# A change to a kernel

A Trainium2 kernel in raw Bass. Each change is traced through the code before it is run; then its result is given, and at the end why.

## The inputs

The reference program's inputs, by name, type and shape:

~~~text
L0_attn_hidden_states: float32 [16, 256, 128]
L0_attn_Wq: float32 [128, 128]
L0_attn_Wk: float32 [128, 128]
L0_attn_Wv: float32 [128, 128]
L0_attn_conv_q: float32 [128, 4]
L0_attn_conv_k: float32 [128, 4]
L0_attn_conv_v: float32 [128, 4]
L0_attn_Wb: float32 [4, 128]
L0_attn_Wmix: float32 [4, 128]
L0_attn_norm_w: float32 [32]
L0_attn_Wo: float32 [128, 128]
L0_ffn_Wq: float32 [128, 128]
L0_ffn_bq: float32 [128]
L0_ffn_Wk: float32 [128, 128]
L0_ffn_bk: float32 [128]
L0_ffn_Wv: float32 [128, 128]
L0_ffn_bv: float32 [128]
L0_ffn_Wo: float32 [128, 128]
L0_ffn_bo: float32 [128]
L0_ffn_gW: float32 [128, 8]
L0_ffn_gb: float32 [8]
L0_ffn_W1: float32 [8, 128, 256]
L0_ffn_b1: float32 [8, 256]
L0_ffn_W2: float32 [8, 256, 128]
L0_ffn_b2: float32 [8, 128]
L0_ffn_ln1_g: float32 [128]
L0_ffn_ln1_b: float32 [128]
L0_ffn_ln2_g: float32 [128]
L0_ffn_ln2_b: float32 [128]
L1_attn_w_in: float32 [128, 512]
L1_attn_conv_w: float32 [256, 1, 4]
L1_attn_conv_b: float32 [256]
L1_attn_w_B: float32 [256, 16]
L1_attn_w_C: float32 [16, 256]
L1_attn_w_out: float32 [256, 128]
L1_ffn_Wg: float32 [8, 128]
L1_ffn_W1: float32 [8, 256, 128]
L1_ffn_W2: float32 [8, 128, 256]
L1_ffn_W3: float32 [8, 256, 128]
L2_attn_w1: float32 [128, 128]
L2_attn_w2: float32 [128, 128]
L2_attn_v: float32 [128, 1]
L2_ffn_centroids: float32 [8, 128]
L2_ffn_ln_g: float32 [128]
L2_ffn_ln_b: float32 [128]
L2_ffn_w1: float32 [8, 128, 512]
L2_ffn_b1: float32 [8, 512]
L2_ffn_w2: float32 [8, 512, 128]
L2_ffn_b2: float32 [8, 128]
L3_attn_pos_embed: float32 [4, 256, 128]
L3_attn_W_Q: float32 [16, 128, 64]
L3_attn_b_Q: float32 [16, 64]
L3_attn_W_K: float32 [16, 128, 64]
L3_attn_b_K: float32 [16, 64]
L3_attn_W_V: float32 [16, 128, 64]
L3_attn_b_V: float32 [16, 64]
L3_attn_W_O: float32 [16, 64, 128]
L3_attn_b_O: float32 [128]
L3_ffn_gate_w: float32 [6, 128]
L3_ffn_gate_b: float32 [6]
L3_ffn_ew1: float32 [6, 128, 128]
L3_ffn_ew2: float32 [6, 128, 128]
L3_ffn_ew3: float32 [6, 128, 128]
L3_ffn_fc1: float32 [128, 128]
L3_ffn_fc2: float32 [128, 128]
L3_ffn_fc3: float32 [128, 128]
~~~

## The kernel

This version passes the check below. Parts that the changes do not touch are left out, as marked.

~~~python
from contextlib import ExitStack, contextmanager
import concourse.bass as bass
import numpy as np
from concourse import mybir
F32 = mybir.dt.float32
BF16 = mybir.dt.bfloat16
I32 = mybir.dt.int32
ALU = mybir.AluOpType
ACT = mybir.ActivationFunctionType
AX = mybir.AxisListType
P = 128
D = 128
BATCH = 16
SEQ = 256
TOK = BATCH * SEQ
BLK = TOK // P
GB = 4
GT = GB * P
GRP = TOK // GT
# ... lines 20 to 24 left out
        step = ctx.enter_context(nc.Fori(0, steps)) if steps > 1 else 0
# ... lines 26 to 35 left out
class Chain:
    def __init__(self, engine, sem):
        self.engine, self.sem, self.count = engine, sem, 0
    def __call__(self, instruction):
        self.count += 1
        instruction.then_inc(self.sem, 1)
        self.engine.wait_ge(self.sem, self.count)
class Memory:
    def __init__(self, nc, ctx):
        self.nc, self.ctx = nc, ctx
    def sb(self, name, shape, dt=F32):
        return self.ctx.enter_context(self.nc.sbuf_tensor(name, shape, dt))
    def psum(self, name, shape, dt=F32):
        return self.ctx.enter_context(self.nc.psum_tensor(name, shape, dt))
# ... lines 50 to 102 left out
WINDOW = 16
# ... lines 104 to 107 left out
        self.ident = mem.sb("ident", [P, P])
        self.ones = mem.sb("ones", [P, P])
        self.triu = mem.sb("triu", [P, P])
# ... lines 111 to 117 left out
        self.xnt = mem.sb("xn_ch", [P, TOK])
# ... lines 119 to 125 left out
        mem = Memory(nc, ctx)
        self.c, self.src, self.dst, self.dst_ch, self.gain, self.shift = c, src, dst, dst_ch, gain, shift
        self.combined, self.router, self.ready, self.banks = combined, router, ready, banks
        self.gate = mem.sb(name + "_gate", [P, 3, GB, D]) if combined else None
# ... lines 130 to 132 left out
        self.bias = mem.sb(name + "_bias", [P, GRP, GB])
# ... lines 134 to 180 left out
        y, spread = self.out(g), [P, GB, D]
# ... lines 182 to 263 left out
WAYS = 16
EXPONENT = 0x7F800000
GONE = 1e30
def experts(nc, c, st, name, src_ch, w_tok, n_exp, chunks, func, w1, w2, b1=None, w3=None, b2=None, residual=None, ready=(), spent=(),
            closing=None, late=(), out=None, fetch=(), fetched=None):
# ... lines 269 to 274 left out
        mem = Memory(nc, ctx)
# ... lines 276 to 281 left out
        py = [mem.psum(f"{name}_py{k}", [P, GB, D]) for k in range(2)]
# ... lines 283 to 470 left out
def top_two(nc, c, st, name, logits, gate_b, n_exp, w_tok, softmax, ready=()):
    with ExitStack() as ctx:
        mem = Memory(nc, ctx)
# ... lines 474 to 477 left out
        wide = [P, BLK, n_exp]
# ... lines 479 to 522 left out
CHUNK = 32
HEADS = 4
HD = 32
CPB = P // CHUNK
MATS = BLK * HEADS * CPB
NSEQ = GT // SEQ
# ... lines 529 to 544 left out
    TAPS = 4
# ... lines 546 to 552 left out
        mem = Memory(nc, ctx)
# ... lines 554 to 559 left out
        gate = mem.sb("gp_gate", [P, CH * SG, 2 * HEADS])
# ... lines 561 to 690 left out
def recur(nc, c, st, m, w_o, norm_w, inv, eps, fetch, fetched):
    with ExitStack() as ctx:
        mem = Memory(nc, ctx)
# ... lines 694 to 701 left out
        state = mem.sb("gr_state", [P, CPB, SG, P])
# ... lines 703 to 706 left out
        py = mem.psum("gr_py", [P, SG, P])
# ... lines 708 to 714 left out
        with phase(nc, names) as (block, _, sems):
# ... lines 716 to 838 left out
            def _(act):
# ... lines 840 to 854 left out
                def save_back(t):
                    act.wait_ge(back_ready, t + 1)
                    act.activation(by_seq[:, :, t, :], py[:, :, :].rearrange("p g (j i) -> p (g j) i", i=CHUNK), ACT.Copy,
                                   scale=norm_w[:, 0:1]).then_inc(back_saved, 1)
# ... lines 859 to 877 left out
            def _(dve):
                link = Chain(dve, dve_step)
                spread = [P, SG, P]
                by_head = lambda t: t.rearrange("p g (h x) -> p g h x", h=HEADS)
                wide = [P, SG, HEADS, HD]
# ... lines 883 to 904 left out
                def scale(t):
# ... lines 906 to 926 left out
            def _(pool):
                by_head = lambda t: t.rearrange("p g (h x) -> p g h x", h=HEADS)
                wide = [P, SG, HEADS, HD]
                def prepare(t):
# ... lines 931 to 938 left out
                    pool.tensor_tensor(by_head(v_rest[:, t % 3, :, :]), by_head(v_tok[:, t % 2, :, :]),
                                       m.v_keep[:, t, :, :].unsqueeze(3).to_broadcast(wide), ALU.mult).then_inc(in_ready, 1)
# ... lines 941 to 945 left out
        with phase(nc, names) as (block, _, (out_ready, out_saved_act, out_saved_dve)):
# ... lines 947 to 955 left out
            def _(act):
                for n in range(0, 8, 2):
                    act.wait_ge(out_ready, n + 1)
                    act.activation(st.s[:, 4 * n:4 * n + 4, :], banks[n][:, :, :], ACT.Copy).then_inc(out_saved_act, 1)
# ... lines 960 to 988 left out
def layers01(nc, c, st, a, landed):
    E, F = 8, 256
    U = E * F // P
    with ExitStack() as ctx:
        mem = Memory(nc, ctx)
# ... lines 994 to 1000 left out
        heads_fetched, ffn_fetched, x_fetched = (ctx.enter_context(nc.semaphore("l0_" + n))
                                                 for n in ("heads_fetched", "ffn_fetched", "x_fetched"))
        with ExitStack() as inner:
            mem = Memory(nc, inner)
            w3 = mem.sb("l0_w_qkv", [P, 3, P])
            taps = mem.sb("l0_taps", [P, 3, 4 * P])
# ... lines 1007 to 1026 left out
            ffn = [(gw[:, :], a["L0_ffn_gW"]), (gb[:, :], a["L0_ffn_gb"]), (norms[:, 0, :], a["L0_ffn_ln1_g"]),
# ... lines 1028 to 1030 left out
        INNER, STATES, TAPS = 256, 16, 4
        PARTS = INNER // P
        E1, H1 = 8, 256
        mem = Memory(nc, ctx)
        next_gw = mem.sb("l1f_gw", [P, E1])
# ... lines 1036 to 1048 stand in the diff
            mem = Memory(nc, inner)
            w_tok = mem.sb("l0f_w_tok", [P, BLK, E])
# ... lines 1051 to 1062 left out
        mem = Memory(nc, ctx)
# ... lines 1064 to 1066 left out
        ffn = [(w1[:, :, :], a["L1_ffn_W1"]), (w3[:, :, :], a["L1_ffn_W3"]), (w2[:, :, :], a["L1_ffn_W2"])]
        sent = nc.dram_tensor("l1x_sent", (TOK, D), F32, kind="Internal").ap()
# ... lines 1069 to 1075 stand in the diff
    HEADS, HD, ROW = 16, 8, 32
    QUADS = HEADS // 4
# ... lines 1078 to 1107 left out
    with ExitStack() as ctx:
        mem = Memory(nc, ctx)
# ... lines 1110 to 1125 left out
        with phase(nc, names, spent=[fetched]) as (block, _, sems):
# ... lines 1127 to 1142 left out
            def _(pool):
# ... lines 1144 to 1149 left out
                wide = [P, CPB, CHUNK, CHUNK]
# ... lines 1151 to 1249 left out
            def _(act):
                act.wait_ge(fetched, count)
                def save_q(n):
# ... lines 1253 to 1256 left out
                    act.activation(q[:, (n // QUADS) % 2, s, :], px[:, 0, :], ACT.Identity, bias=bq[:, s:s + 1]).then_inc(q_saved, 1)
                def exp(n):
# ... lines 1259 to 1262 left out
                    act.activation(prob[:, (n // 2) % 2, pair, :, :].rearrange("p g t s -> p g (t s)"),
                                   pst[:, :, :, :].rearrange("p g t s -> p g (t s)"), ACT.Exp, scale=SCALE).then_inc(exp_ready, 1)
                def save_z(n):
                    act.wait_ge(pz_ready, z_turn["pv", n] + 1)
                    act.activation(z[:, n % 2, :], pz[:, 0, :], ACT.Copy).then_inc(pz_free, 1)
# ... lines 1268 to 1271 left out
                def save_flip(b):
                    act.wait_ge(pz_ready, z_turn["flip", b] + 1)
                    act.activation(zt[:, :], pz[:, 0, :], ACT.Identity, bias=bv[:, 0:1]).then_inc(pz_free, 1)
# ... lines 1275 to 1289 left out
            def _(dve):
# ... lines 1291 to 1298 left out
                def highest(m):
# ... lines 1300 to 1304 left out
                    dve.tensor_reduce(to, ps[m % 2][:, :, :, :], AX.X, ALU.max, negate=True).then_inc(max_ready, 1)
# ... lines 1306 to 1338 left out
                        if what == "out":
                            add_out(n)
# ... lines 1341 to 1368 stand in the diff
        base = mem.sb("l1c_base", [P, E, T])
        thr = mem.sb("l1c_thr", [P, E, T])
        reached = mem.sb("l1c_reached", [P, E, T, BLK])
        part = mem.sb("l1c_part", [P, E, T])
        over = mem.sb("l1c_over", [P, E, T])
        kept = mem.sb("l1c_kept", [P, E])
# ... lines 1375 to 1393 stand in the diff
            def _(sp):
                for to, what in fetch:
                    sp.dma_start(to, what).then_inc(fetched, 16)
                sp.dma_start(sent.rearrange("(b p) d -> p b d", p=P), st.xn[:, :, :]).then_inc(kept_in_dram, 16)
                sp.dma_start(made.rearrange("(b p) d -> p b d", p=P), c.zero[:, 0:1, 0:D].to_broadcast([P, BLK, D])).then_inc(kept_in_dram, 16)
                sp.wait_ge(kept_in_dram, 32)
# ... lines 1400 to 1447 stand in the diff
                        for n in range(CH):
# ... lines 1449 to 1457 stand in the diff
                    pe.matmul(p_count[:, 0:E], c.ones[:, :], part[:, :, 0], start=True, stop=True)
                    pe.wait_ge(tie_ready, 1)
                    pe.matmul(p_before, c.ones[:, :], seen[:, :, :], start=True, stop=False)
                    pe.matmul(p_before, behind[:, :], tie[:, :, :], start=False, stop=True).then_inc(before_ready, 1)
                def first_places():
                    pe.wait_ge(lane_ready, 1)
                    pe.matmul(p_count[:, 0:E], c.triu[:, :], kept[:, :], start=True, stop=True).then_inc(first_ready, 1)
# ... lines 1465 to 1579 stand in the diff
                    if n + 1 < ROUNDS:
# ... lines 1581 to 1586 stand in the diff
                    if n + 1 < ROUNDS:
                        dve.scalar_tensor_tensor(thr[:, :, :], kept[:, :].unsqueeze(2).to_broadcast(rows), width[:, n:n + 1], base[:, :, :],
                                                 ALU.mult, ALU.add)
                    step(dve.scalar_tensor_tensor(low[:, :], kept[:, :], width[:, n:n + 1], low[:, :], ALU.mult, ALU.add))
                def find_ties():
                    step(dve.tensor_tensor(tie[:, :, :], score[:, :, :], low[:, :].unsqueeze(2).to_broadcast(spread), ALU.is_ge))
                    step(dve.tensor_scalar(low[:, :], low[:, :], width[:, ROUNDS - 1:ROUNDS], None, ALU.add))
# ... lines 1594 to 1600 stand in the diff
                    room = reached[:, :, 0, :]
                    dve.wait_ge(before_ready, 1)
                    step(dve.tensor_scalar(need[:, :], p_count[:, 0:E], -1.0, float(COUNT), ALU.mult, ALU.add))
                    step(dve.tensor_tensor(room, p_before, need[:, :].unsqueeze(2).to_broadcast(spread), ALU.is_lt))
                    step(dve.tensor_tensor(room, room, tie[:, :, :], ALU.mult))
                    step(dve.tensor_tensor(chosen[:, :, :], chosen[:, :, :], room, ALU.add))
# ... lines 1607 to 1618 stand in the diff
                    step(dve.tensor_scalar(seen[:, :, :], seen[:, :, :], -1.0, None, ALU.add))
                    step(dve.tensor_scalar(r.high[:, :, :], seen[:, :, :], float(P), None, ALU.is_ge))
                    for n in range(2, GB):
# ... lines 1622 to 1669 stand in the diff
        self.quarter = mem.sb("l1x_quarter", [P, GB])
# ... lines 1671 to 1673 left out
        self.piece = mem.sb("l1x_piece", [P, n_exp, BLK, 3], BF16)
def gathered_experts(nc, c, st, r, sent, made, E, chunks, w1, w3, w2, ready, landed, spent):
    V = 5
    with ExitStack() as ctx:
        mem = Memory(nc, ctx)
# ... lines 1679 to 1684 left out
        rows = mem.sb("l1x_rows", [P, E, GB, D])
# ... lines 1686 to 1693 left out
        py = mem.psum("l1x_py", [P, GB, D])
# ... lines 1695 to 1697 left out
        with phase(nc, gathers + names, spent=spent) as (block, _, sems):
# ... lines 1699 to 1728 left out
            def _(pe):
# ... lines 1730 to 1752 left out
                def down(e):
# ... lines 1754 to 1760 left out
                    ins.then_inc(y_ready, 1)
# ... lines 1762 to 1783 left out
            def _(dve):
                dve.wait_ge(*ready)
                link = Chain(dve, dve_step)
                def build(e):
                    if e >= 2:
                        dve.wait_ge(listed, e - 1)
                    wide = [P, BLK, GB]
# ... lines 1791 to 1810 left out
                def gate(u):
                    e, f = u // chunks, u % chunks
                    dve.wait_ge(act_ready, u + 1)
                    dve.wait_ge(h3_ready, u + 1)
                    if f == 0 and e >= 2:
                        dve.wait_ge(y_ready, e - 1)
                    dve.tensor_tensor(hidden[:, e % 2, f, :], ph3[u % 2][:, :], act_out[:, u % 2, :], ALU.mult).then_inc(hidden_ready, 1)
# ... lines 1818 to 1842 left out
def layer2_mix_and_choose(nc, c, st, band, w1, w2, v, ready, scores, chosen, slot, src_tok, sent, n_exp, count, spent):
# ... lines 1844 to 1849 left out
    PER = 8
    LEAD = 2
    TURNS = n_exp - 1
    ROUNDS = PER - 2
    T = WAYS - 1
    with ExitStack() as ctx:
        mem = Memory(nc, ctx)
        v_place = mem.sb("l2_v_place", [P, CHUNKS, WIDE])
        pick = mem.sb("l2_pick", [P, CHUNKS, KG])
        padded = mem.sb("l2_padded", [P, 2, WINDOW - 1 + SEQ])
        q = mem.sb("l2_q", [P, 2, SEQ])
        th = mem.sb("l2_tanh", [P, 2, WINDOW, SEQ])
        score = mem.sb("l2_score", [P, 2, SEQ])
# ... lines 1863 to 1871 left out
        biggest = mem.sb("l2c_biggest", [P, 1])
        bound = mem.sb("l2c_bound", [P, 1])
        index = mem.sb("l2c_index", [P, T])
        width = mem.sb("l2c_width", [P, ROUNDS])
        offsets = mem.sb("l2c_offsets", [P, ROUNDS, T])
        low = mem.sb("l2c_low", [P, 1])
        base = mem.sb("l2c_base", [P, T])
        thr = mem.sb("l2c_thr", [P, T])
        reached = mem.sb("l2c_reached", [P, T, BLK])
# ... lines 1881 to 1884 left out
        before = mem.sb("l2c_before", [P, BLK + 1])
        one = mem.sb("l2c_one", [P, n_exp * BLK])
        need = mem.sb("l2c_need", [P, 1])
# ... lines 1888 to 1891 left out
        p_count = mem.psum("l2c_count", [P, 4 * P])
# ... lines 1893 to 1925 left out
                def project(b):
                    if b >= 2:
                        pe.wait_ge(pq_saved, 2 * (b - 1))
                    x = st.xnt[:, b * SEQ:(b + 1) * SEQ]
                    pe.matmul(pp[b % 2][:, 0, :], w2[:, :], x, start=True, stop=True)
                    pe.matmul(pp[b % 2][:, 1, :], w1[:, :], x, start=True, stop=True).then_inc(proj_ready, 1)
# ... lines 1932 to 1963 left out
                def count_over(m, n):
                    e, s = divmod(CHUNKS * (m - LEAD) + n, PER)
                    if not 0 <= e < TURNS:
                        return
                    if s < ROUNDS:
                        pe.wait_ge(part_ready, (ROUNDS + 1) * e + s + 1)
                        pe.matmul(p_count[:, 0:T], c.ones[:, :], part[:, :], start=True, stop=True).then_inc(count_ready, 1)
                    elif s == ROUNDS:
                        pe.wait_ge(part_ready, (ROUNDS + 1) * (e + 1))
                        pe.matmul(p_count[:, 0:1], c.ones[:, :], part[:, 0:1], start=True, stop=True).then_inc(count_ready, 1)
                        pe.wait_ge(tie_ready, e + 1)
                        pe.matmul(p_before, c.ones[:, :], before[:, 0:BLK], start=True, stop=False)
                        pe.matmul(p_before, c.triu[:, :], tie[:, :], start=False, stop=True).then_inc(before_ready, 1)
# ... lines 1977 to 2021 left out
                def save_out(b):
                    act.wait_ge(out_ready, b + 1)
                    act.activation(st.s[:, 2 * b:2 * b + 2, :], po[:, :, :], ACT.Copy).then_inc(out_saved, 1)
# ... lines 2025 to 2078 left out
                def shift(g):
                    dve.wait_ge(score_turned, SET * (g + 1))
                    link(dve.tensor_reduce(small[:, :], pw[:, :, :], AX.X, ALU.max))
                    dve.tensor_tensor(prob[:, 2 * SET * g:2 * SET * (g + 1), :], pw[:, :, :],
                                      small[:, :].unsqueeze(2).to_broadcast([P, 2 * SET, WINDOW]), ALU.subtract).then_inc(shifted, 1)
                def share(g):
                    some = prob[:, 2 * SET * g:2 * SET * (g + 1), :]
                    dve.wait_ge(exp_ready, g + 1)
                    link(dve.tensor_reduce(small[:, :], some, AX.X, ALU.add))
                    link(dve.reciprocal(small[:, :], small[:, :]))
                    dve.tensor_tensor(some, some, small[:, :].unsqueeze(2).to_broadcast([P, 2 * SET, WINDOW]), ALU.mult)\
                       .then_inc(weight_ready, 1)
# ... lines 2091 to 2135 left out
                def count_back(e, s):
                    if s < ROUNDS:
                        dve.wait_ge(count_ready, (ROUNDS + 1) * e + s + 1)
                        step(dve.tensor_scalar(over[:, :], p_count[:, 0:T], count - 0.5, None, ALU.is_ge, ALU.add, accum_out=kept[:, :]))
                        if s + 1 < ROUNDS:
                            dve.scalar_tensor_tensor(thr[:, :], kept[:, 0:1].to_broadcast([P, T]), width[:, s:s + 1], base[:, :],
                                                     ALU.mult, ALU.add)
                        step(dve.scalar_tensor_tensor(low[:, :], kept[:, :], width[:, s:s + 1], low[:, :], ALU.mult, ALU.add))
# ... lines 2144 to 2186 left out
def layers23(nc, c, st, a, out, landed):
    E, F = 8, 512
# ... lines 2189 to 2191 left out
    with ExitStack() as ctx:
        mem = Memory(nc, ctx)
# ... lines 2194 to 2198 left out
        fetched, ffn_fetched = (ctx.enter_context(nc.semaphore("l2_" + n)) for n in ("fetched", "ffn_fetched"))
# ... lines 2200 to 2224 left out
        NEXT, HEADS, HD = 6, 16, 64
        PAIRS = HEADS // 2
        mem = Memory(nc, ctx)
# ... lines 2228 to 2231 left out
        next_fetched, next_ffn_fetched = (ctx.enter_context(nc.semaphore("l3_" + n)) for n in ("fetched", "ffn_fetched"))
# ... lines 2233 to 2253 left out
        mem = Memory(nc, ctx)
# ... lines 2255 to 2258 left out
def layer3_attention(nc, c, st, w, ready, fetch, fetched, spent):
    HEADS, HD = 16, 64
# ... lines 2261 to 2275 left out
        mem = Memory(nc, ctx)
# ... lines 2277 to 2418 left out
                def save_z(g):
                    b, n = g // PAIRS, g % PAIRS
                    act.wait_ge(z_ready, g + 1)
                    if b >= 2 and n == 0:
                        act.wait_ge(job_ready, turn_of["out", b - 2, 0] + 1)
                    act.activation(z[:, b % 2, n, :], pz[:, 0:SEQ], ACT.Identity, bias=bv[:, n:n + 1]).then_inc(z_saved, 1)
# ... lines 2425 to 2491 left out
        mem = Memory(nc, ctx)
        made = nc.dram_tensor("l2x_made", (TOK, D), F32, kind="Internal").ap()
        rows = mem.sb("l2x_rows", [P, BLK, D])
# ... lines 2495 to 2500 left out
        py = [inner.enter_context(nc.psum_tensor(f"l2x_py{n}", [P, GB, D], F32)) for n in range(2)]
# ... lines 2502 to 2630 left out
CH = SEQ // CHUNK
SG = BATCH // CPB
def gated_stack(nc, a, out):
    with ExitStack() as ctx:
        mem = Memory(nc, ctx)
        c, st = Constants(mem), State(mem)
# ... lines 2637 to 2642 left out
def rows(b, n=128):
# ... lines 2644 to 2722 left out
~~~

## The check

Each version is built for the chip and then run in the instruction-level simulator with its race detector on. The run must end, and the outputs must be finite and agree with the reference within bounds. A version can fail by a data race, a semaphore race, a deadlock, NaN or inf, wrong values, a read of memory that it has not written, or a refusal by the build. The simulator fills memory that was never written with NaN and refuses most reads of bytes that still belong to an earlier tile.

## Change 1, to the kernel above

~~~diff
--- before.py
+++ after.py
@@ -1036,13 +1036,16 @@
         score = mem.sb("l1f_score", [P, E1, BLK])
         next_fetched, next_ffn_fetched = (ctx.enter_context(nc.semaphore("l1_" + n)) for n in ("fetched", "ffn_fetched"))
         w_in = mem.sb("l1_w_in", [P, 2 * PARTS, P])
-        conv_w = mem.sb("l1_conv_w", [P, PARTS, TAPS])
+        taps = mem.sb("l1_taps", [P, P, PARTS, TAPS])
         conv_b = mem.sb("l1_conv_b", [P, PARTS])
-        w_b = mem.sb("l1_w_b", [P, PARTS, STATES])
-        w_c = mem.sb("l1_w_c", [STATES, PARTS, P])
+        w_b = mem.sb("l1_w_b", [P, PARTS, 2 * STATES])
+        w_c = mem.sb("l1_w_c", [3 * STATES, PARTS, P])
         w_out = mem.sb("l1_w_out", [P, PARTS, D])
-        next_fetch = [(next_gw[:, :], a["L1_ffn_Wg"]), (w_in[:, :, :], a["L1_attn_w_in"]), (conv_w[:, :, :], a["L1_attn_conv_w"]),
-                      (conv_b[:, :], a["L1_attn_conv_b"]), (w_b[:, :, :], a["L1_attn_w_B"]), (w_c[:, :, :], a["L1_attn_w_C"]),
+        next_fetch = [(next_gw[:, :], a["L1_ffn_Wg"]), (w_in[:, :, :], a["L1_attn_w_in"]),
+                      (taps[:, :, :, :].rearrange("p c n k -> p (c n k)"),
+                       a["L1_attn_conv_w"].rearrange("c n k -> (c n k)").unsqueeze(0).to_broadcast([P, INNER * TAPS])),
+                      (conv_b[:, :], a["L1_attn_conv_b"]), (w_b[:, :, 0:STATES], a["L1_attn_w_B"]),
+                      (w_c[0:STATES, :, :], a["L1_attn_w_C"]), (w_c[2 * STATES:, :, :], a["L1_attn_w_C"]),
                       (w_out[:, :, :], a["L1_attn_w_out"])]
         next_ready = (next_fetched, 16 * len(next_fetch))
         with ExitStack() as inner:
@@ -1069,7 +1072,7 @@
         made = nc.dram_tensor("l1x_made", (TOK, D), F32, kind="Internal").ap()
         r = Routes(mem, E1)
         chosen = mem.sb("l1f_chosen", [P, E1, BLK])
-        layer1_mix_and_choose(nc, c, st, (w_in, conv_w, conv_b, w_b, w_c, w_out), next_ready, ffn, next_ffn_fetched, [next_fetched],
+        layer1_mix_and_choose(nc, c, st, (w_in, taps, conv_b, w_b, w_c, w_out), next_ready, ffn, next_ffn_fetched, [next_fetched],
                               score, chosen, r, sent, made)
         gathered_experts(nc, c, st, r, sent, made, E1, H1 // P, w1, w3, w2, (next_ffn_fetched, 16 * len(ffn)), landed, [next_ffn_fetched])
 def attention16(nc, c, st, m, h, inv, eps, at, fetched, count):
@@ -1341,28 +1344,35 @@
 def layer1_mix_and_choose(nc, c, st, w, ready, fetch, fetched, spent, score, chosen, r, sent, made):
     INNER, STATES, TAPS = 256, 16, 4
     CH = INNER // P
-    PAD = TAPS - 1
     NSEQ = GT // SEQ
+    ROWS = 32
     E, T, ROUNDS = 8, 3, 12
     COUNT = TOK // E
     with ExitStack() as ctx:
         mem = Memory(nc, ctx)
-        w_in, conv_w, conv_b, w_b, w_c, w_out = w
-        padded = mem.sb("l1_padded", [P, 2, CH, NSEQ, PAD + SEQ])
-        conv = mem.sb("l1_conv", [P, 2, CH, NSEQ, SEQ])
-        zs = mem.sb("l1_zs", [P, 3, CH, GT])
-        decay = mem.sb("l1_decay", [STATES, SEQ])
-        drive = mem.sb("l1_drive", [STATES, 2, NSEQ, SEQ])
-        state = mem.sb("l1_state", [STATES, 2, NSEQ, SEQ])
+        w_in, taps, conv_b, w_b, w_c, w_out = w
+        w_x = mem.sb("l1_w_x", [P, CH, TAPS, P])
+        xc = mem.sb("l1_xc", [P, 2, CH, NSEQ, SEQ])
+        zs = mem.sb("l1_zs", [P, 2, CH, GT])
+        decay = mem.sb("l1_decay", [NSEQ * ROWS, SEQ])
+        drive = mem.sb("l1_drive", [NSEQ * ROWS, 2, SEQ])
+        state = mem.sb("l1_state", [NSEQ * ROWS, 2, SEQ])
         yz = mem.sb("l1_yz", [P, 2, CH, GT])
-        p_in = [mem.psum(f"l1_p_in{n}", [P, NSEQ, SEQ]) for n in range(2 * CH)]
-        p_b = mem.psum("l1_p_b", [STATES, NSEQ, SEQ])
-        p_y = mem.psum("l1_p_y", [P, GT])
+        p_x = [mem.psum(f"l1_p_x{n}", [P, NSEQ, SEQ]) for n in range(CH)]
+        p_z = mem.psum("l1_p_z", [P, GT])
+        p_b = mem.psum("l1_p_b", [NSEQ * ROWS, SEQ])
+        p_y = [mem.psum(f"l1_p_y{s}", [P, CH, SEQ]) for s in range(NSEQ)]
         p_count = mem.psum("l1c_count", [P, 4 * P])
         p_before = p_count[:, 2 * P:2 * P + E * BLK].rearrange("p (e b) -> p e b", e=E)
-        biggest = mem.sb("l1c_biggest", [P, 1])
-        bound = mem.sb("l1c_bound", [P, 1])
+        p_o = mem.psum("l1_p_o", [P, GB, D])
+        own = mem.sb("l1c_own", [P, E + 1])
+        top = mem.sb("l1c_top", [E + 1, 1])
+        diagonal = mem.sb("l1c_diagonal", [E + 1, E + 1])
+        tops = mem.sb("l1c_tops", [P, E + 1])
+        bound = tops[:, E:E + 1]
+        expo = mem.sb("l1s_expo", [P, E, BLK])
         index = mem.sb("l1c_index", [P, T])
+        unit = mem.sb("l1c_unit", [P, ROUNDS])
         width = mem.sb("l1c_width", [P, ROUNDS])
         offsets = mem.sb("l1c_offsets", [P, ROUNDS, T])
         low = mem.sb("l1c_low", [P, E])
@@ -1375,19 +1385,16 @@
         tie = mem.sb("l1c_tie", [P, E, BLK])
         seen = mem.sb("l1c_seen", [P, E, BLK])
         need = mem.sb("l1c_need", [P, E])
-        best = mem.sb("l1s_best", [P, E])
-        top = mem.sb("l1s_top", [P, E])
         fresh = mem.sb("l1s_fresh", [P, E, BLK])
         behind = mem.sb("l1s_behind", [P, P])
-        p_o = mem.psum("l1_p_o", [P, GB, D])
-        names = ["l1_" + n for n in ("set", "in_ready", "x_saved", "tap_ready", "z_saved", "dve_step", "conv_ready", "xc_ready",
+        names = ["l1_" + n for n in ("set", "taps_ready", "x_ready", "z_ready", "z_saved", "xc_ready",
                                      "b_ready", "drive_ready", "state_ready", "y_ready", "yz_ready", "o_ready", "o_saved", "row_set",
-                                     "biggest_ready", "bound_ready", "best_ready", "top_ready", "choose_step", "part_ready", "count_ready",
+                                     "own_ready", "own_turned", "diagonal_ready", "tops_ready", "choose_step", "part_ready", "count_ready",
                                      "tie_ready", "before_ready", "shifted", "exp_ready", "lane_ready", "first_ready", "share_ready",
                                      "sum_ready", "kept_in_dram")]
         with phase(nc, names, spent=spent) as (block, _, sems):
-            (set_, in_ready, x_saved, tap_ready, z_saved, dve_step, conv_ready, xc_ready, b_ready, drive_ready, state_ready,
-             y_ready, yz_ready, o_ready, o_saved, row_set, biggest_ready, bound_ready, best_ready, top_ready, choose_step, part_ready,
+            (set_, taps_ready, x_ready, z_ready, z_saved, xc_ready, b_ready, drive_ready, state_ready,
+             y_ready, yz_ready, o_ready, o_saved, row_set, own_ready, own_turned, diagonal_ready, tops_ready, choose_step, part_ready,
              count_ready, tie_ready, before_ready, shifted, exp_ready, lane_ready, first_ready, share_ready, sum_ready,
              kept_in_dram) = sems
             @block.sync
@@ -1400,48 +1407,61 @@
             @block.gpsimd
             def _(pool):
                 exact = dict(channel_multiplier=0, allow_small_or_imprecise_dtypes=True)
-                pool.memset(padded[:, :, :, :, :], 0.0).then_inc(set_, 1)
+                pool.wait_ge(*ready)
+                pool.memset(w_b[:, :, STATES:], 0.0).then_inc(taps_ready, 1)
+                for n in range(CH):
+                    pool.tensor_tensor(w_x[:, n, :, :], taps[:, :, n, :].rearrange("p c k -> p k c"), w_in[:, n, :].unsqueeze(1).to_broadcast([P, TAPS, P]), ALU.mult)\
+                        .then_inc(taps_ready, 1)
+                pool.iota(index[:, :], pattern=[[1, T]], base=1, **exact).then_inc(set_, 1)
+                for n in range(ROUNDS):
+                    pool.memset(unit[:, n:n + 1], 4.0 / (T + 1) ** (n + 1)).then_inc(set_, 1)
                 pool.memset(decay[:, :], 0.9).then_inc(set_, 1)
-                pool.iota(index[:, :], pattern=[[1, T]], base=1, **exact).then_inc(row_set, 1)
-                pool.wait_ge(biggest_ready, 1)
-                pool.partition_all_reduce(bound[:, :], biggest[:, :], P, bass.bass_isa.ReduceOp.max).then_inc(bound_ready, 1)
-                pool.wait_ge(best_ready, 1)
-                pool.partition_all_reduce(top[:, :], best[:, :], P, bass.bass_isa.ReduceOp.max).then_inc(top_ready, 1)
                 pool.memset(fresh[:, :, :], 1.0).then_inc(row_set, 1)
                 pool.iota(r.column[:, :], pattern=[[1, P]], base=0, **exact).then_inc(row_set, 1)
                 pool.iota(r.quarter[:, :], pattern=[[1, GB]], base=0, **exact).then_inc(row_set, 1)
                 pool.iota(r.number[:, :, 0], pattern=[[1, BLK]], base=0, **exact).then_inc(row_set, 1)
                 pool.iota(r.number[:, :, 1], pattern=[[0, BLK]], base=0, channel_multiplier=1, allow_small_or_imprecise_dtypes=True)\
                     .then_inc(row_set, 1)
-                pool.wait_ge(row_set, 6)
+                pool.wait_ge(row_set, 5)
                 pool.memset(fresh[:, :, 0:1], 0.0).then_inc(row_set, 1)
             @block.tensor
             def _(pe):
                 pe.wait_ge(*ready)
-                def project(g):
-                    for n in range(2 * CH):
-                        if g >= 1:
-                            if n < CH:
-                                pe.wait_ge(tap_ready, CH * (g - 1) + n + 1)
-                            else:
-                                pe.wait_ge(z_saved, CH * (g - 1) + n - CH + 1)
-                        pe.matmul(p_in[n][:, :, :], w_in[:, n, :], st.xnt[:, g * GT:(g + 1) * GT], start=True, stop=True)\
-                          .then_inc(in_ready, 1)
+                x_at = st.xnt[:, :].rearrange("p (s l) -> p s l", s=BATCH)
+                def convolve(g, n):
+                    if g == 0:
+                        pe.wait_ge(taps_ready, n + 2)
+                    else:
+                        pe.wait_ge(xc_ready, CH * (g - 1) + n + 1)
+                    for lag in range(TAPS):
+                        ins = pe.matmul(p_x[n][:, :, lag:], w_x[:, n, TAPS - 1 - lag, :],
+                                        x_at[:, g * NSEQ:(g + 1) * NSEQ, 0:SEQ - lag], start=(lag == 0), stop=(lag == TAPS - 1),
+                                        skip_group_check=True)
+                    ins.then_inc(x_ready, 1)
+                def project(g, n):
+                    if CH * g + n >= 1:
+                        pe.wait_ge(z_saved, CH * g + n)
+                    pe.matmul(p_z[:, :], w_in[:, CH + n, :], st.xnt[:, g * GT:(g + 1) * GT], start=True, stop=True).then_inc(z_ready, 1)
                 def drive_in(g):
                     if g >= 1:
                         pe.wait_ge(drive_ready, g)
                     for n in range(CH):
                         pe.wait_ge(xc_ready, CH * g + n + 1)
-                        ins = pe.matmul(p_b[:, :, :], w_b[:, n, :], conv[:, g % 2, n, :, :], start=(n == 0), stop=(n == CH - 1))
+                        for s in range(NSEQ):
+                            ins = pe.matmul(p_b[s * ROWS:(s + 1) * ROWS, :], w_b[:, n, :], xc[:, g % 2, n, s, :],
+                                            start=(n == 0), stop=(n == CH - 1), skip_group_check=True)
                     ins.then_inc(b_ready, 1)
-                def read_out(g, n):
-                    if n == 0:
-                        pe.wait_ge(state_ready, NSEQ * (g + 1))
-                    if CH * g + n >= 1:
-                        pe.wait_ge(yz_ready, CH * g + n)
-                    pe.matmul(p_y[:, :], w_c[:, n, :], state[:, g % 2, :, :], start=True, stop=True).then_inc(y_ready, 1)
+                def read_out(g):
+                    pe.wait_ge(state_ready, g + 1)
+                    if g >= 1:
+                        pe.wait_ge(yz_ready, NSEQ * g)
+                    for n in range(CH):
+                        for s in range(NSEQ):
+                            seq = slice(s * ROWS, s * ROWS + STATES)
+                            ins = pe.matmul(p_y[s][:, n, :], w_c[seq, n, :], state[seq, g % 2, :], start=True, stop=True)
+                    ins.then_inc(y_ready, 1)
                 def mix_out(g):
-                    pe.wait_ge(yz_ready, CH * (g + 1))
+                    pe.wait_ge(yz_ready, NSEQ * (g + 1))
                     if g >= 1:
                         pe.wait_ge(o_saved, g)
                     for j in range(GB):
@@ -1449,9 +1469,15 @@
                             ins = pe.matmul(p_o[:, j, :], yz[:, g % 2, n, j * P:(j + 1) * P], w_out[:, n, :],
                                             start=(n == 0), stop=(n == CH - 1))
                     ins.then_inc(o_ready, 1)
-                def count_over(r):
-                    if r < ROUNDS:
-                        pe.wait_ge(part_ready, r + 1)
+                def turn_own():
+                    pe.wait_ge(own_ready, 1)
+                    pe.transpose(p_count[0:E + 1, 0:P], own[:, :], c.ident[:, :]).then_inc(own_turned, 1)
+                def spread_tops():
+                    pe.wait_ge(diagonal_ready, 1)
+                    pe.matmul(p_count[:, P:P + E + 1], c.ones[0:E + 1, :], diagonal[:, :], start=True, stop=True).then_inc(tops_ready, 1)
+                def count_over(n):
+                    if n < ROUNDS:
+                        pe.wait_ge(part_ready, n + 1)
                         pe.matmul(p_count[:, 0:E * T], c.ones[:, :], part[:, :, :], start=True, stop=True).then_inc(count_ready, 1)
                 def settle_ties():
                     pe.wait_ge(part_ready, ROUNDS + 1)
@@ -1465,115 +1491,117 @@
                 def sums():
                     pe.wait_ge(share_ready, 1)
                     pe.matmul(p_count[:, 2 * E:3 * E], c.ones[:, :], need[:, :], start=True, stop=True).then_inc(sum_ready, 1)
-                for m in range(GRP + 3):
-                    count_over(2 * m)
+                project(0, 0)
+                turn_own()
+                spread_tops()
+                for m in range(GRP + 1):
                     if m < GRP:
-                        project(m)
-                    if 0 <= m - 2 < GRP:
-                        read_out(m - 2, 0)
-                    count_over(2 * m + 1)
-                    if 0 <= m - 1 < GRP:
-                        drive_in(m - 1)
+                        convolve(m, 0)
+                    if m >= 1:
+                        count_over(2 * m)
+                    if 1 <= m < GRP:
+                        project(m, 0)
+                    if m >= 1:
+                        read_out(m - 1)
+                    if m < GRP:
+                        convolve(m, 1)
+                    if m == GRP - 2:
+                        settle_ties()
                     if m == GRP - 1:
-                        settle_ties()
-                    if 0 <= m - 2 < GRP:
-                        read_out(m - 2, 1)
-                    if 0 <= m - 3 < GRP:
-                        mix_out(m - 3)
-                    if m == GRP:
                         first_places()
-                    if m == GRP + 2:
+                    if m == 0:
+                        count_over(0)
+                    if m < GRP:
+                        project(m, 1)
+                    if m >= 1:
+                        count_over(2 * m + 1)
+                    if m < GRP:
+                        drive_in(m)
+                    if m == 0:
+                        count_over(1)
+                    if m >= 1:
+                        mix_out(m - 1)
+                    if m == GRP - 1:
                         sums()
             @block.scalar
             def _(act):
                 act.wait_ge(*ready)
-                def save_x(g):
-                    for n in range(CH):
-                        act.wait_ge(in_ready, 2 * CH * g + n + 1)
-                        if g >= 2:
-                            act.wait_ge(conv_ready, CH * (g - 2) + n + 1)
-                            act.wait_ge(b_ready, g - 1)
-                        act.activation(padded[:, g % 2, n, :, PAD:], p_in[n][:, :, :], ACT.Copy).then_inc(x_saved, 1)
-                        act.activation(conv[:, g % 2, n, :, :], p_in[n][:, :, :], ACT.Copy, scale=conv_w[:, n, PAD:TAPS])\
-                           .then_inc(tap_ready, 1)
-                def save_z(g):
-                    for n in range(CH):
-                        act.wait_ge(in_ready, 2 * CH * g + CH + n + 1)
-                        if g >= 3:
-                            act.wait_ge(yz_ready, CH * (g - 3) + n + 1)
-                        act.activation(zs[:, g % 3, n, :].rearrange("p (a b) -> p a b", a=NSEQ), p_in[CH + n][:, :, :], ACT.Silu)\
-                           .then_inc(z_saved, 1)
-                def activate(g):
-                    for n in range(CH):
-                        act.wait_ge(conv_ready, CH * g + n + 1)
-                        act.activation(conv[:, g % 2, n, :, :], conv[:, g % 2, n, :, :], ACT.Silu, bias=conv_b[:, n:n + 1])\
-                           .then_inc(xc_ready, 1)
+                def save_z(g, n):
+                    act.wait_ge(z_ready, CH * g + n + 1)
+                    if g >= 2:
+                        act.wait_ge(yz_ready, NSEQ * (g - 1))
+                    act.activation(zs[:, g % 2, n, :], p_z[:, :], ACT.Silu).then_inc(z_saved, 1)
+                def activate(g, n):
+                    act.wait_ge(x_ready, CH * g + n + 1)
+                    if g >= 2:
+                        act.wait_ge(b_ready, g - 1)
+                    act.activation(xc[:, g % 2, n, :, :], p_x[n][:, :, :], ACT.Silu, bias=conv_b[:, n:n + 1]).then_inc(xc_ready, 1)
                 def save_drive(g):
                     act.wait_ge(b_ready, g + 1)
                     if g >= 2:
-                        act.wait_ge(state_ready, NSEQ * (g - 1))
-                    act.activation(drive[:, g % 2, :, :], p_b[:, :, :], ACT.Copy, scale=0.1).then_inc(drive_ready, 1)
+                        act.wait_ge(state_ready, g - 1)
+                    act.activation(drive[:, g % 2, :], p_b[:, :], ACT.Copy, scale=0.1).then_inc(drive_ready, 1)
                 def save_out(g):
                     act.wait_ge(o_ready, g + 1)
                     act.activation(st.s[:, g * GB:(g + 1) * GB, :], p_o[:, :, :], ACT.Copy).then_inc(o_saved, 1)
-                act.wait_ge(set_, 2)
-                for m in range(GRP + 3):
-                    if m < GRP:
-                        save_x(m)
-                        save_z(m)
+                act.wait_ge(shifted, 1)
+                act.activation(expo[:, :, :], expo[:, :, :], ACT.Exp).then_inc(exp_ready, 1)
+                for m in range(GRP + 2):
+                    if m == 0:
+                        save_z(0, 0)
                     if 0 <= m - 1 < GRP:
                         save_drive(m - 1)
+                    if 0 <= m - 2 < GRP:
+                        save_out(m - 2)
                     if m < GRP:
-                        activate(m)
-                    if 0 <= m - 3 < GRP:
-                        save_out(m - 3)
-                    if m == GRP + 1:
-                        act.wait_ge(shifted, 1)
-                        act.activation(score[:, :, :], score[:, :, :], ACT.Exp).then_inc(exp_ready, 1)
+                        activate(m, 0)
+                        if m >= 1:
+                            save_z(m, 0)
+                        activate(m, 1)
+                        save_z(m, 1)
             @block.vector
             def _(dve):
                 dve.wait_ge(*ready)
-                link = Chain(dve, dve_step)
-                def convolve(g, n):
-                    dve.wait_ge(x_saved, CH * g + n + 1)
-                    dve.wait_ge(tap_ready, CH * g + n + 1)
-                    out = conv[:, g % 2, n, :, :]
-                    for k in range(PAD):
-                        ins = dve.scalar_tensor_tensor(out, padded[:, g % 2, n, :, k:k + SEQ], conv_w[:, n, k:k + 1], out,
-                                                       ALU.mult, ALU.add)
-                        if k < PAD - 1:
-                            link(ins)
-                    ins.then_inc(conv_ready, 1)
+                step = Chain(dve, choose_step)
+                wide, spread, rows = [P, E, T, BLK], [P, E, BLK], [P, E, T]
                 def scan(g):
                     dve.wait_ge(drive_ready, g + 1)
                     if g >= 2:
-                        dve.wait_ge(y_ready, CH * (g - 1))
-                    for s in range(NSEQ):
-                        dve.tensor_tensor_scan(state[:, g % 2, s, :], decay[:, :], drive[:, g % 2, s, :], 0.0, ALU.mult, ALU.add)\
-                           .then_inc(state_ready, 1)
-                def gate(g, n):
-                    dve.wait_ge(y_ready, CH * g + n + 1)
-                    dve.wait_ge(z_saved, CH * g + n + 1)
+                        dve.wait_ge(y_ready, g - 1)
+                    dve.tensor_tensor_scan(state[:, g % 2, :], decay[:, :], drive[:, g % 2, :], 0.0, ALU.mult, ALU.add)\
+                       .then_inc(state_ready, 1)
+                def gate(g, s):
+                    dve.wait_ge(y_ready, g + 1)
+                    dve.wait_ge(z_saved, CH * (g + 1))
                     if g >= 2:
                         dve.wait_ge(o_ready, g - 1)
-                    dve.tensor_tensor(yz[:, g % 2, n, :], p_y[:, :], zs[:, g % 3, n, :], ALU.mult).then_inc(yz_ready, 1)
-                step = Chain(dve, choose_step)
-                wide, spread, rows = [P, E, T, BLK], [P, E, BLK], [P, E, T]
+                    seq = slice(s * SEQ, (s + 1) * SEQ)
+                    dve.tensor_tensor(yz[:, g % 2, :, seq], p_y[s][:, :, :], zs[:, g % 2, :, seq], ALU.mult).then_inc(yz_ready, 1)
+                def extremes():
+                    dve.tensor_reduce(own[:, 0:E], score[:, :, :], AX.X, ALU.max)
+                    step(dve.tensor_reduce(own[:, E:], score[:, :, :], AX.XY, ALU.max, apply_absolute_value=True))
+                    dve.tensor_scalar(own[:, E:], own[:, E:], 1e-30, None, ALU.max).then_inc(own_ready, 1)
+                    step(dve.tensor_scalar(behind[:, :], c.triu[:, :], -1.0, None, ALU.add))
+                    dve.wait_ge(set_, ROUNDS + 2)
+                    step(dve.tensor_tensor(offsets[:, :, :], unit[:, :].unsqueeze(2).to_broadcast([P, ROUNDS, T]),
+                                           index[:, :].unsqueeze(1).to_broadcast([P, ROUNDS, T]), ALU.mult))
+                    dve.wait_ge(own_turned, 1)
+                    step(dve.tensor_reduce(top[:, :], p_count[0:E + 1, 0:P], AX.X, ALU.max))
+                    dve.tensor_scalar(diagonal[:, :], c.ident[0:E + 1, 0:E + 1], top[:, :], None, ALU.mult).then_inc(diagonal_ready, 1)
                 def set_up():
-                    dve.wait_ge(bound_ready, 1)
-                    step(dve.tensor_scalar(bound[:, :].bitcast(I32), bound[:, :].bitcast(I32), EXPONENT, None, ALU.bitwise_and))
-                    step(dve.tensor_scalar(bound[:, :], bound[:, :], 2.0, None, ALU.mult))
-                    dve.wait_ge(row_set, 1)
-                    for n in range(ROUNDS):
-                        ins = dve.tensor_scalar(width[:, n:n + 1], bound[:, :], 2.0 / (T + 1) ** (n + 1), None, ALU.mult)
-                    step(ins)
-                    for n in range(ROUNDS):
-                        ins = dve.tensor_scalar(offsets[:, n, :], index[:, :], width[:, n:n + 1], None, ALU.mult)
-                    step(ins)
-                    step(dve.tensor_scalar(low[:, :], bound[:, 0:1].to_broadcast([P, E]), -1.0, None, ALU.mult))
+                    dve.wait_ge(tops_ready, 1)
+                    step(dve.tensor_copy(tops[:, :], p_count[:, P:P + E + 1]))
+                    dve.tensor_tensor(expo[:, :, :], score[:, :, :], tops[:, 0:E].unsqueeze(2).to_broadcast(spread), ALU.subtract)\
+                       .then_inc(shifted, 1)
+                    step(dve.tensor_scalar(bound.bitcast(I32), bound.bitcast(I32), EXPONENT, None, ALU.bitwise_and))
+                    dve.tensor_scalar(width[:, :], unit[:, :], bound, None, ALU.mult)
+                    dve.tensor_scalar(low[:, :], bound.to_broadcast([P, E]), -2.0, None, ALU.mult)
+                    step(dve.tensor_scalar(offsets[:, :, :], offsets[:, :, :], bound, None, ALU.mult))
                     step(dve.tensor_tensor(thr[:, :, :], low[:, :].unsqueeze(2).to_broadcast(rows),
                                            offsets[:, 0, :].unsqueeze(1).to_broadcast(rows), ALU.add))
                 def count_front(n):
+                    if n >= ROUNDS:
+                        return
                     step(dve.tensor_tensor(reached[:, :, :, :], score[:, :, :].unsqueeze(2).to_broadcast(wide),
                                            thr[:, :, :].unsqueeze(3).to_broadcast(wide), ALU.is_ge))
                     dve.tensor_reduce(part[:, :, :], reached[:, :, :, :], AX.X, ALU.add).then_inc(part_ready, 1)
@@ -1581,6 +1609,8 @@
                         dve.tensor_tensor(base[:, :, :], low[:, :].unsqueeze(2).to_broadcast(rows),
                                           offsets[:, n + 1, :].unsqueeze(1).to_broadcast(rows), ALU.add)
                 def count_back(n):
+                    if n >= ROUNDS:
+                        return
                     dve.wait_ge(count_ready, n + 1)
                     step(dve.tensor_scalar(over[:, :, :], p_count[:, 0:E * T].rearrange("p (e t) -> p e t", e=E), COUNT - 0.5, None, ALU.is_ge))
                     step(dve.tensor_reduce(kept[:, :], over[:, :, :], AX.X, ALU.add))
@@ -1594,7 +1624,7 @@
                     step(dve.tensor_tensor(chosen[:, :, :], score[:, :, :], low[:, :].unsqueeze(2).to_broadcast(spread), ALU.is_ge))
                     dve.tensor_reduce(part[:, :, 0], chosen[:, :, :], AX.X, ALU.add).then_inc(part_ready, 1)
                     step(dve.tensor_tensor(tie[:, :, :], tie[:, :, :], chosen[:, :, :], ALU.subtract))
-                    dve.wait_ge(row_set, 7)
+                    dve.wait_ge(row_set, 6)
                     dve.tensor_tensor_scan(seen[:, :, :].rearrange("p e b -> p (e b)"), fresh[:, :, :].rearrange("p e b -> p (e b)"),
                                            tie[:, :, :].rearrange("p e b -> p (e b)"), 0.0, ALU.mult, ALU.add).then_inc(tie_ready, 1)
                 def take_ties():
@@ -1607,12 +1637,11 @@
                     step(dve.tensor_tensor_scan(seen[:, :, :].rearrange("p e b -> p (e b)"), fresh[:, :, :].rearrange("p e b -> p (e b)"),
                                                 chosen[:, :, :].rearrange("p e b -> p (e b)"), 0.0, ALU.mult, ALU.add))
                     dve.tensor_copy(kept[:, :], seen[:, :, BLK - 1]).then_inc(lane_ready, 1)
-                def shift():
-                    dve.wait_ge(top_ready, 1)
-                    dve.tensor_tensor(score[:, :, :], score[:, :, :], top[:, :].unsqueeze(2).to_broadcast(spread), ALU.subtract)\
-                       .then_inc(shifted, 1)
+                def weigh_chosen():
+                    dve.wait_ge(exp_ready, 1)
+                    step(dve.tensor_tensor(expo[:, :, :], expo[:, :, :], chosen[:, :, :], ALU.mult))
+                    dve.tensor_reduce(need[:, :], expo[:, :, :], AX.X, ALU.add).then_inc(share_ready, 1)
                 def find_places():
-                    q = reached[:, :, 0, :]
                     dve.wait_ge(first_ready, 1)
                     step(dve.tensor_tensor(seen[:, :, :], seen[:, :, :], p_count[:, 0:E].unsqueeze(2).to_broadcast(spread), ALU.add))
                     step(dve.tensor_tensor(seen[:, :, :], seen[:, :, :], chosen[:, :, :], ALU.mult))
@@ -1622,48 +1651,33 @@
                         step(dve.scalar_tensor_tensor(r.high[:, :, :], seen[:, :, :], float(n * P), r.high[:, :, :], ALU.is_ge, ALU.add))
                     step(dve.scalar_tensor_tensor(r.lane[:, :, :], r.high[:, :, :], -float(P), seen[:, :, :], ALU.mult, ALU.add))
                 def share():
-                    dve.wait_ge(exp_ready, 1)
-                    step(dve.tensor_tensor(score[:, :, :], score[:, :, :], chosen[:, :, :], ALU.mult))
-                    dve.tensor_reduce(need[:, :], score[:, :, :], AX.X, ALU.add).then_inc(share_ready, 1)
                     dve.wait_ge(sum_ready, 1)
                     step(dve.reciprocal(need[:, :], p_count[:, 2 * E:3 * E]))
-                    step(dve.tensor_tensor(score[:, :, :], score[:, :, :], need[:, :].unsqueeze(2).to_broadcast(spread), ALU.mult))
+                    step(dve.tensor_tensor(expo[:, :, :], expo[:, :, :], need[:, :].unsqueeze(2).to_broadcast(spread), ALU.mult))
                     for n in range(3):
-                        step(dve.tensor_copy(r.piece[:, :, :, n], score[:, :, :]))
+                        step(dve.tensor_copy(r.piece[:, :, :, n], expo[:, :, :]))
                         if n < 2:
-                            step(dve.tensor_tensor(score[:, :, :], score[:, :, :], r.piece[:, :, :, n], ALU.subtract))
-                step(dve.tensor_reduce(biggest[:, :], score[:, :, :], AX.XY, ALU.max, apply_absolute_value=True))
-                dve.tensor_scalar(biggest[:, :], biggest[:, :], 1e-30, None, ALU.max).then_inc(biggest_ready, 1)
-                dve.tensor_reduce(best[:, :], score[:, :, :], AX.X, ALU.max).then_inc(best_ready, 1)
-                dve.tensor_scalar(behind[:, :], c.triu[:, :], -1.0, None, ALU.add)
-                dve.wait_ge(set_, 2)
+                            step(dve.tensor_tensor(expo[:, :, :], expo[:, :, :], r.piece[:, :, :, n], ALU.subtract))
+                extremes()
                 set_up()
-                for m in range(GRP + 3):
-                    if 2 * m < ROUNDS:
-                        count_front(2 * m)
-                    if 0 <= m - 2 < GRP:
-                        gate(m - 2, 0)
-                    if m < GRP:
-                        convolve(m, 0)
-                    if 2 * m < ROUNDS:
-                        count_back(2 * m)
-                        count_front(2 * m + 1)
-                    if m < GRP:
-                        convolve(m, 1)
+                for m in range(GRP + 1):
+                    if m >= 1:
+                        scan(m - 1)
+                    count_front(2 * m)
+                    if m == GRP - 2:
+                        find_ties()
+                    if m >= 1:
+                        gate(m - 1, 0)
+                        gate(m - 1, 1)
+                    count_back(2 * m)
+                    count_front(2 * m + 1)
+                    count_back(2 * m + 1)
+                    if m == GRP - 2:
+                        take_ties()
                     if m == GRP - 1:
-                        find_ties()
-                    if 0 <= m - 2 < GRP:
-                        gate(m - 2, 1)
-                    if 0 <= m - 1 < GRP:
-                        scan(m - 1)
-                    if 2 * m < ROUNDS:
-                        count_back(2 * m + 1)
-                    if m == GRP - 1:
-                        take_ties()
-                        shift()
-                    if m == GRP:
+                        weigh_chosen()
                         find_places()
-                share()
+                        share()
 class Routes:
     def __init__(self, mem, n_exp):
         self.column = mem.sb("l1x_column", [P, P])
~~~

### Trace

1. The hunks in order.
 - Fetch: `conv_w` becomes `taps` [P,P,2,4] (4 KiB per partition, broadcast load), `w_b` widens to 32 columns, `w_c` to 48 rows and is loaded twice.
 - Call site: passes `taps`.
 - Buffers: `padded` and `conv` go; `w_x`, `xc`, a two-slot `zs`, 64-row `decay`/`drive`/`state`, `own`/`top`/`diagonal`/`tops`, `expo` and `unit` come. PSUM is `p_x`×2, `p_z`, `p_b`, `p_y`×2, `p_count`, `p_o`.
 - Pool: builds `w_x` and `unit`; the all-reduces go.
 - PE: convolution by four matmuls, `turn_own`, `spread_tops`, new loop order.
 - ACT: early Exp on `expo`, new order.
 - DVE: no convolution, one scan per group, `weigh_chosen` split out of `share`.

2. Fetch. `next_fetch` has 8 entries and `next_ready` is computed as 16*8 = 128. The flattened tap load holds 128*2*4 = 1024 = `INNER * TAPS` elements, which fits. `w_c` rows 16 to 31 stay unwritten; `seq = slice(s * ROWS, s * ROWS + STATES)` reads only 0:16 and 32:48. `w_b[:, :, STATES:]` is zeroed by Pool after `pool.wait_ge(*ready)`. Its increment makes `taps_ready` 1, and the two products make 2 and 3. `convolve(0, 1)` waits for 3 before any `drive_in`, so all of `w_b` is written.

3. Is the convolution the same sum? The old tap k multiplied x[t+k-3]. The new lag uses `w_x[:, n, TAPS - 1 - lag, :]`, hence k = 3-lag on x[t-lag]. Lag 0 starts the group over the whole bank; lags 1 to 3 add into columns `lag:`, whose bits are set. Each sequence is sliced separately, so no value crosses from one to the next.

4. `p_b` has two 32-row outputs, in different quadrants. The Trainium skill's PSUM page gives the zero region as bank × quadrants, so the `start` for s=1 leaves s=0 alone. Rows 16–31 become zero drive. `read_out` takes row starts 0 and 32 for both operands and sends them to separate tensors `p_y[0]` and `p_y[1]`. `p_b` is only 1 KiB per partition; whether a raw PSUM allocation pads it to a bank is not printed. With padding the total is eight banks. This stays open, without weight in the verdict.

5. Slots and semaphores.
 - g=0: no reuse waits.
 - g=2: `activate` waits `b_ready` 1, `save_z` waits `yz_ready` 2, `save_drive` waits `state_ready` 1, `scan` waits `y_ready` 1, `gate` waits `o_ready` 1. Each is the last reader of slot 0.
 - g=7: 6, 12, 6, 6, 6, which match.
 - Single banks: `convolve(g, n)` waits for the activation of (g-1, n), `project` waits for the preceding `z_saved`, `read_out(g)` for `yz_ready` 2g, and `mix_out` for `o_saved` g.

6. Start-up deadlock? PE does `project(0, 0)`, then `turn_own` waits on `own_ready`, which DVE gives first in `extremes`. DVE then waits `set_` 14: one iota, 12 unit columns, `decay`. Pool needs nothing from PE. `own_turned`, `diagonal_ready` and `tops_ready` follow alternately. ACT's `shifted` comes from `set_up`. At m=0, `count_over(1)` needs part 2, which DVE reaches after `count_back(0)`. At m=1, `scan(0)` needs `drive_in(0)`, already issued. No cycle appears.

7. Values of the search. Old width: (2·pow2)·2/4^(n+1); new: `unit` 4/4^(n+1) times pow2. `low` is -2·pow2 both ways. `diagonal` through `c.ones[0:E + 1, :]` puts each top on all partitions. `expo` reads `tops[:, 0:E]` while the bit mask changes only column E. Exp works on `expo`, so `score` stays whole for counting. `row_set` has five increments, then `fresh` makes six, matching the DVE wait.

8. `p_count` is one bank of 512 columns that several steps share. Transpose, tops and counting alternate: each PE write waits on an increment DVE issues after its last read. At m=6 `settle_ties` needs part 13, issued after `count_back(11)`; `take_ties` reads only after `before_ready`. `first_places` waits `lane_ready`, which follows those reads.

9. Does that hold for `sums`? Formerly `find_places` ran at m=GRP, and `share` later issued `share_ready`. So that increment followed the read `p_count[:, 0:E].unsqueeze(2)`, which carries its own `step` wait. Now `weigh_chosen` issues `.then_inc(share_ready, 1)` first, and only afterwards does `find_places` do `dve.wait_ge(first_ready, 1)` and read `p_count[:, 0:E]`. PE's `sums` waits `share_ready` 1 and writes `p_count[:, 2 * E:3 * E]`. Columns 0:8 and 16:24 differ, but bank and partitions are the same.

10. Does some other wait close it? PE at m=7, after `first_places`: `project(7, 1)` waits `z_saved` 15; `drive_in(7)` waits `drive_ready` 7 and `xc_ready` 16; `mix_out(6)` waits `yz_ready` 14 and `o_saved` 6. The DVE increments behind these are at latest `gate(6, 1)`, before `weigh_chosen`. On the ACT side, `save_z(7, ·)` needs `yz_ready` 12 and `save_drive(6)` needs only `b_ready` 7 and `state_ready` 5. None follows the `find_places` read. In the other direction DVE waits `sum_ready` only in `share`, after that read. The two accesses are unordered.

11. Do disjoint columns excuse it? The Trainium skill's PSUM page says a TensorE write and a VectorE read in one bank × quadrant collide even at disjoint columns, and asks for guarding by bank. PE still has matmuls to do after `first_places`, so the read may often come first in time; no semaphore says so.

12. Remaining: `share` reads `p_count` after `sum_ready`; `need` is overwritten after PE has read it. The phase buffers shrink by roughly 11 KiB while `taps` adds 4 KiB outside; the full space total is not available.

13. Weighing: values, slots and progress hold. The one fault found is the unordered pair `sums` write against `find_places` read in the `p_count` bank, caused by moving `share_ready` ahead of the read. An order-based race check should report it; a check that looks only at overlap in time could miss it. The forecast is a data race by PSUM bank conflict.

Verdict before the run: it fails with a data race (chance of passing: 27 in 100).

### Result

The version failed with a data race.

~~~text
PsumBankConflict: PSUM bank conflict (core 0): PE WRITE(l1c_count) and the earlier DVE READ(l1c_count) both use PSUM bank 6, partitions 0-31, and nothing orders them: the earlier instruction is DVE instruction #1310 and engine PE is only synchronized with DVE instructions through #1309.
Prior Instruction I-11928 : DVE TensorTensor wait:S[l1_first_ready]>=1 out=[dt.float32@l1c_seen_set:[[256, 128], [1, 256]]] in=[dt.float32@l1c_seen_set:[[256, 128], [1, 256]], dt.float32@l1c_count_set:[[512, 128], [1, 8], [0, 32]]] op=AluOpType.add  update:S[l1_choose_step]++1
Current Instruction I-11511 :  PE Matmult wait:S[l1_share_ready]>=1 out=[dt.float32@l1c_count_set+16:[[512, 128], [1, 8]]] in=[dt.float32@l1c_need_set:[[8, 128], [1, 8]], dt.float32@ones_set:[[128, 128], [1, 128]]] start_tensor_calc=True stop_tensor_calc=True tile_size=(128, 128) tile_position=(0, 0)  update:S[l1_sum_ready]++1
~~~

## Trying a fix

Step 9 names the fault: I-11928, DVE #1310 on `first_ready`, is the `find_places` read. I-11511 is the `sums` write, waiting only on `share_ready`, hence #1309. The repair issues `share_ready` after that read; swapping two calls supplies it without a new semaphore.

~~~diff
--- before.py
+++ after.py
@@ -1676,6 +1676,6 @@
                         take_ties()
                     if m == GRP - 1:
+                        find_places()
                         weigh_chosen()
-                        find_places()
                         share()
 class Routes:
~~~

The read in `find_places` carries a `step` wait, so `share_ready`, now issued later on DVE, orders `sums` after it. `first_places` precedes `sums` on PE and needs only `lane_ready`, so no cycle arises. `find_places` touches neither `expo` nor `need`, and counts and space stay as they were. The remaining risk is a fault after the stopping point: the last group or the final comparison of values. Chance of passing: 88 in 100.

The patched version passed the check.

The run confirms that, with the two calls swapped, the pair is ordered and the rest of the check holds; the patched version was not run on a chip. The patch cures the fault. It gives up the chance for `sums` to run beside `find_places`. Moving only `dve.wait_ge(first_ready, 1)` and the `step` line that reads `p_count[:, 0:E]` ahead of `weigh_chosen()` would keep more of that overlap; no run tested it.

## Why change 1 failed

The rule comes from the message and the Trainium skill's PSUM page: a TensorE write and a VectorE read in one bank × quadrant collide, disjoint columns included. Before the change, `find_places()` stood inside the loop and `share()`, which held the increment, came after it. Whenever the two overlap on a chip, it would raise `PSUM_COLLISION`, and the read could return wrong data; how often they would overlap was not measured.

The trace in hindsight. The forecast was right. Steps 9 to 11 decided it and hold: the increment that now goes out early, the other waits that do not close the gap, and the disjoint columns that excuse nothing.

Step 4 left the padding of `p_b` open, as allocation is not printed. Bank 6 for `l1c_count`, after six PSUM tensors, likely means that each took a whole bank. Step 12 had no full space total; the patched version was built and passed, so space did not stop it. Step 11's guess that the read may come first in time matches "the earlier DVE READ".

To carry over. When a change splits or reorders work that issues a semaphore increment, check every access that used to precede that increment against what the waiting engine does next: the same bytes in SBUF, the same bank × quadrant in PSUM. Disjoint columns of one bank × quadrant do not replace the lost order.
